# A change to a kernel

A Trainium2 kernel in Tile for eight cores. Each change is traced through the code before it is run; then its result is given, and at the end why.

## The inputs

From the reference program:

~~~python
kernel_name = 'mk_seq_preln_d1_jaxref_r8_926a77'
~~~

The reference program's inputs, by name, type and shape, before any split over the cores:

~~~text
L0_attn_hidden_states: bfloat16 [8, 512, 256]
L0_attn_wq: bfloat16 [256, 256]
L0_attn_wk: bfloat16 [256, 256]
L0_attn_wv: bfloat16 [256, 256]
L0_attn_wo: bfloat16 [256, 256]
L0_attn_rel_pos: bfloat16 [127, 8]
L0_ffn_w_gate_up: bfloat16 [2048, 256]
L0_ffn_w_proj: bfloat16 [256, 1024]
~~~

## The kernel

This version passes the check below.

~~~python
import math
import numpy as np
import ml_dtypes
import concourse.bass as bass
import concourse.tile as tile
from concourse import mybir
F32 = mybir.dt.float32
BF16 = mybir.dt.bfloat16
ALU = mybir.AluOpType
ACT = mybir.ActivationFunctionType
AX = mybir.AxisListType
ENG = mybir.EngineType
S = 512
D = 256
NH = 32
HD = 8
NJ = 8
SQ8 = math.sqrt(8.0)
KAPPA = 2.4
BAND = 252
ND = 4
BLOCKS = [(0, 256), (256, 128), (384, 128)]
GROUP = [list(range(8))]
def input_shard_spec():
    ax = ("core_a", "core_b", "hbm")
    return {
        "L0_attn_hidden_states": (ax, None, None),
        "L0_ffn_w_gate_up": (ax, None),
        "L0_ffn_w_proj": (None, ax),
    }
def _constants():
    q = np.arange(512)
    kc = np.zeros((128, 512), np.float32)
    sm = np.zeros((16, 640), np.float32)
    f = np.zeros((128, 388), np.float32)
    for g in range(4):
        kc[32 * g + 8:32 * g + 16] = -2.0
        kc[32 * g + 16:32 * g + 24] = 1.0
        for r in range(2):
            for c in range(4):
                kc[32 * g + 24 + 4 * r + c] = (q // 128) == c
    for kind in range(2):
        for r in range(2):
            for c in range(4):
                p = 8 * kind + 4 * r + c
                for g in range(4):
                    sm[p, 32 * g + 24 + 4 * r + c] = 1.0
                sm[p, 128:640] = (q < c * 128 - 62) if kind == 0 else (q > c * 128 + 189)
                f[p, 0] = float(r == 1)
                f[p, 1] = 1.0 if r == 0 else -1.0
    eye = np.concatenate([np.eye(128), np.eye(128)[::-1], kc], axis=1)
    f[:, 2] = np.where((np.arange(128) % 32) // 8 == 1, 0.0, -3e38)
    j = np.arange(380)
    f[np.clip(252 - j, 0, 126), 8 + j] = 1.0
    bf = ml_dtypes.bfloat16
    return sm.astype(bf), eye.astype(bf), f
def kernel(tc, ins, outs):
    nc = tc.nc
    V, A, T, G = nc.vector, nc.scalar, nc.tensor, nc.gpsimd
    x_in = ins["L0_attn_hidden_states"]
    out = outs[0]
    sm_np, eye_np, cf_np = _constants()
    sm_d = nc.inline_tensor(sm_np, name="csm")
    eye_d = nc.inline_tensor(eye_np, name="ceye")
    cf_d = nc.inline_tensor(cf_np, name="cf32")
    scrc_d = nc.inline_tensor(np.broadcast_to(eye_np[None, :, 256:768], (4, 128, 512)).copy(), name="cscr")
    scr_k = nc.dram_tensor("scr_k", [4, 128, S], BF16)
    scr_q = nc.dram_tensor("scr_q", [4, 128, S], BF16)
    brow_d = nc.dram_tensor("brow_scratch", [1, 384], BF16)
    with (
        tc.sbuf_pool(name="persist", bufs=1) as pp,
        tc.sbuf_pool(name="work", bufs=2) as wk,
        tc.sbuf_pool(name="epool", bufs=16) as ep,
        tc.psum_pool(name="ps_s", bufs=2) as ps,
        tc.psum_pool(name="ps_v", bufs=1) as pv,
        tc.psum_pool(name="ps_m", bufs=3) as pm,
        tc.manual_schedule(engines={ENG.PE, ENG.DVE, ENG.Activation, ENG.Pool, ENG.SP}),
    ):
        x = pp.tile([128, 4, D], BF16, name="x")
        wraw = {}
        def load_x(h):
            nc.sync.dma_start(out=x[:, 2 * h:2 * h + 2, :],
                              in_=x_in[0, 256 * h:256 * h + 256, :].rearrange("(t p) d -> p t d", p=128))
        def load_w(n, e):
            wraw[n] = pp.tile([128, 2, D], BF16, name="raw_" + n)
            e.dma_start(out=wraw[n][:], in_=ins["L0_attn_" + n][:, :].rearrange("(c p) d -> p c d", p=128))
        eye = pp.tile([128, 768], BF16, name="eye")
        cf = pp.tile([128, 388], F32, name="cf_sb")
        sm = pp.tile([16, 640], BF16, name="sm")
        rp = pp.tile([127, HD], BF16, name="rp")
        rp16 = pp.tile([16, HD], BF16, name="rp16")
        rpa = ins["L0_attn_rel_pos"][:, :]
        load_w("wk", nc.scalar)
        load_x(0)
        nc.scalar.dma_start(out=eye[:, 0:128], in_=eye_d[:, 0:128])
        load_w("wq", nc.sync)
        load_x(1)
        nc.sync.dma_start(out=rp16[0:8, :], in_=bass.AP(rpa.tensor, 126 * HD, [[0, 8], [1, HD]]))
        nc.sync.dma_start(out=rp16[8:16, :], in_=bass.AP(rpa.tensor, 0, [[0, 8], [1, HD]]))
        nc.sync.dma_start(out=cf[:, 0:8], in_=cf_d[:, 0:8])
        nc.sync.dma_start(out=sm[:], in_=sm_d[:, :])
        nc.sync.dma_start(out=eye[:, 128:768], in_=eye_d[:, 128:768])
        nc.sync.dma_start(out=rp[:], in_=ins["L0_attn_rel_pos"][:, :])
        nc.sync.dma_start(out=cf[:, 8:388], in_=cf_d[:, 8:388])
        load_w("wv", nc.sync)
        load_w("wo", nc.sync)
        wg = pp.tile([128, 2, D], BF16, name="wg")
        nc.sync.dma_start(out=wg[:], in_=ins["L0_ffn_w_gate_up"][:, :].rearrange("(c p) d -> p c d", p=128))
        wpj = pp.tile([128, 2, 128], BF16, name="wpj")
        nc.sync.dma_start(out=wpj[:], in_=ins["L0_ffn_w_proj"][:, :].rearrange("(c p) d -> p c d", p=128))
        ident = eye[:, 0:128]
        flip = eye[:, 128:256]
        kconst = eye[:, 256:768]
        lim = cf[:, 2:3]
        wz = pp.tile([128, 512], BF16, name="wz")
        V.memset(wz[:], 0.0)
        def warm(n):
            for _ in range(n):
                p = pv.tile([128, 512], F32, name="v")
                T.matmul(p[:], wz[:, 0:128], wz[:], start=True, stop=True)
        wqT = pp.tile([128, 2, ND, 4, 32], BF16, name="wqT")
        wkT = pp.tile([128, 2, ND, 4, 32], BF16, name="wkT")
        V.memset(wkT[:].bitcast(F32), 0.0)
        V.memset(wqT[:].bitcast(F32), 0.0)
        neghalf = pp.tile([128, 4], F32, name="neghalf")
        G.memset(neghalf[:], -0.5)
        half = pp.tile([128, 2], F32, name="half")
        G.memset(half[:], 0.5)
        erow = pp.tile([1, 384], BF16, name="erow")
        G.memset(erow[:], 0.0)
        vaug = pp.tile([128, 4, NH, 32], BF16, name="vaug")
        G.memset(vaug[:].rearrange("p t h d -> p (t h d)").bitcast(F32), 0.0)
        ones = pp.tile([128, 1], BF16, name="ones")
        def ln_stats(src, n, pre):
            st = wk.tile([128, n, 6], F32, name=pre + "st")
            mv = wk.tile([128, n, 2], F32, name=pre + "mv")
            ve = wk.tile([128, n], F32, name=pre + "ve")
            for t in range(n):
                V.bn_stats(out=st[:, t, :], in_=src[:, t, :])
            for t in range(n):
                V.bn_aggr(out=mv[:, t, :], in_=st[:, t, :])
            V.tensor_scalar(out=ve[:], in0=mv[:, :, 1], scalar1=1e-5, scalar2=None, op0=ALU.add)
            return mv, ve
        def ln_pow(ve, n, pre):
            rs = wk.tile([128, n], F32, name=pre + "rs")
            G.tensor_tensor(out=rs[:], in0=ve[:], in1=neghalf[:, 0:n], op=ALU.pow)
            return rs
        def ln_norm(src, n, dst, mv, rs):
            for t in range(n):
                V.tensor_scalar(out=dst[:, t, :], in0=src[:, t, :], scalar1=mv[:, t, 0:1],
                                scalar2=rs[:, t:t + 1], op0=ALU.subtract, op1=ALU.mult)
        def wtr(src):
            p = pm.tile([128, 2, D], BF16, name="m")
            for c in range(2):
                for o in range(2):
                    T.transpose(p[:, c, o * 128:(o + 1) * 128], src[:, o, c * 128:(c + 1) * 128], ident)
            return p
        def pad_copy(p, dst, o):
            A.copy(out=dst[:, :, :, :, o:o + 8].rearrange("p c j g d -> p c (j g) d"),
                   in_=p[:, :, 0:32 * ND].rearrange("p c (n d) -> p c n d", d=8))
        warm(8)
        xn = pp.tile([128, 4, D], BF16, name="xn")
        xnT = pp.tile([128, 2, S], BF16, name="xnT")
        sqs = wk.tile([128, 2, D], F32, name="sqs")
        kn = pp.tile([128, 2], F32, name="kn")
        for c in range(2):
            A.activation(out=sqs[:, c, :], in_=wraw["wk"][:, c, :], func=ACT.Square, accum_out=kn[:, c:c + 1])
        mv0, ve0 = ln_stats(x[:, 0:2, :], 2, "a")
        rs0 = ln_pow(ve0, 2, "a")
        G.tensor_tensor(out=kn[:], in0=kn[:], in1=half[:], op=ALU.pow)
        mv1, ve1 = ln_stats(x[:, 2:4, :], 2, "a")
        rs1 = ln_pow(ve1, 2, "a")
        G.memset(vaug[:, :, :, 8:9], 1.0)
        G.memset(ones[:], 1.0)
        fr = pp.tile([16, 1], F32, name="fr")
        V.tensor_reduce(out=fr[:], in_=rp16[:], axis=AX.X, op=ALU.add)
        V.tensor_scalar(out=fr[:], in0=fr[:], scalar1=SQ8 / HD, scalar2=None, op0=ALU.mult)
        ln_norm(x[:, 0:2, :], 2, xn[:, 0:2, :], mv0, rs0)
        fh = pp.tile([16, 1], BF16, name="fh")
        V.tensor_copy(out=fh[:], in_=fr[:])
        wqs = pp.tile([128, 2, D], BF16, name="raw_wqs")
        for c in range(2):
            V.tensor_scalar(out=wqs[:, c, :], in0=wraw["wq"][:, c, :], scalar1=kn[:, c:c + 1], scalar2=KAPPA,
                            op0=ALU.mult, op1=ALU.mult)
        fb = pp.tile([16, 1], F32, name="fb")
        V.tensor_tensor(out=fb[:], in0=fh[:], in1=cf[0:16, 1:2], op=ALU.mult)
        fs = pp.tile([16, 1], F32, name="fs")
        V.scalar_tensor_tensor(out=fs[:], in0=fr[:], scalar=cf[0:16, 0:1], in1=fb[:], op0=ALU.mult, op1=ALU.add)
        selT = pp.tile([16, 128], BF16, name="selT")
        V.tensor_scalar(out=selT[:], in0=sm[:, 0:128], scalar1=fs[:], scalar2=None, op0=ALU.mult)
        dense = pp.tile([128, 3, 2, 128], BF16, name="dense")
        pwk = wtr(wraw["wk"])
        pad_copy(pwk, wkT, 0)
        pwq = wtr(wraw["wq"])
        pad_copy(pwq, wqT, 0)
        def xtrans(h):
            xp = ps.tile([128, 2, 256], BF16, name="s")
            for t in range(2):
                for c in range(2):
                    T.transpose(xp[:, c, t * 128:(t + 1) * 128], xn[:, 2 * h + t, c * 128:(c + 1) * 128], ident)
            V.tensor_copy(out=xnT[:, :, 256 * h:256 * h + 256], in_=xp[:])
        warm(2)
        xtrans(0)
        ln_norm(x[:, 2:4, :], 2, xn[:, 2:4, :], mv1, rs1)
        pwqs = wtr(wqs)
        pad_copy(pwqs, wqT, 8)
        pad_copy(pwqs, wqT, 16)
        qconst = pp.tile([128, S], BF16, name="qconst")
        pqc = ps.tile([128, S], F32, name="s")
        T.matmul(pqc[:], selT[:], sm[:, 128:640], start=True, stop=True)
        A.copy(out=qconst[:], in_=pqc[:])
        A.copy(out=dense[:, 0], in_=pwk[:, :, 128:256])
        A.copy(out=dense[:, 1], in_=pwq[:, :, 128:256])
        A.copy(out=dense[:, 2], in_=pwqs[:, :, 128:256])
        warm(1)
        qa = [pp.tile([128, S], BF16, name=f"qa{j}") for j in range(NJ)]
        ka = [pp.tile([128, S], BF16, name=f"ka{j}") for j in range(NJ)]
        qd = pp.tile([128, 4, S], BF16, name="qd")
        nc.sync.dma_start(out=scr_k[:, :, :], in_=scrc_d[:, :, :])
        def proj_mm(j, isq, lo, n):
            w = (wqT if isq else wkT)
            p = pm.tile([128, n], F32, name="m")
            for c in range(2):
                T.matmul(p[:], w[:, c, j, :, :].rearrange("p g d -> p (g d)"), xnT[:, c, lo:lo + n],
                         start=(c == 0), stop=(c == 1))
            return p
        def proj_ev(p, j, isq, lo, n):
            if isq:
                V.scalar_tensor_tensor(out=qa[j][:, lo:lo + n], in0=p[:], scalar=lim, in1=qconst[:, lo:lo + n],
                                       op0=ALU.max, op1=ALU.add)
            else:
                V.tensor_tensor(out=ka[j][:, lo:lo + n], in0=p[:], in1=kconst[:, lo:lo + n], op=ALU.add)
        band = pp.tile([128, BAND], BF16, name="band")
        bandr = pp.tile([128, BAND], BF16, name="bandr")
        wvT = pp.tile([128, 2, D], BF16, name="wvT")
        woT = pp.tile([128, 2, D], BF16, name="woT")
        ctxn = pp.tile([128, 4, D], BF16, name="ctxn")
        rcs = pp.tile([128, 4, NJ, 4, 1], F32, name="rcs")
        h1 = pp.tile([128, 4, D], F32, name="h1")
        wall = pp.tile([128, 8, 768], BF16, name="wall")
        class Grp:
            pass
        units = []
        for b, (q0, Q) in enumerate(BLOCKS):
            for j in range(NJ):
                g = Grp()
                g.b, g.q0, g.Q, g.j, g.es = b, q0, Q, j, {}
                nch = 512 // Q
                for cp in range(4 // nch):
                    for gp in range(2):
                        units.append((g, gp, [cp * nch + k for k in range(nch)]))
                g.last = len(units) - 1
        NU = len(units)
        stiles = {}
        def qk(u, dummy=0):
            g, gp, cs = units[u]
            sp = ps.tile([128, 2, len(cs), g.Q], F32, name="s")
            if dummy:
                spf = sp[:].rearrange("p a b q -> p (a b q)")
                T.matmul(spf[:, 0:dummy], wz[:, 0:128], wz[:, 0:dummy], start=True, stop=True)
            for ci, c in enumerate(cs):
                for gg in range(2):
                    h = gp * 2 + gg
                    T.matmul(sp[:, gg, ci, :], ka[g.j][32 * h:32 * h + 32, c * 128:(c + 1) * 128],
                             qa[g.j][32 * h:32 * h + 32, g.q0:g.q0 + g.Q], start=True, stop=True,
                             tile_position=(32 * h, 0))
            stiles[u] = sp
        def expu(u):
            g, gp, cs = units[u]
            e = ep.tile([128, 2, len(cs), g.Q], BF16, name="e")
            A.activation(out=e[:], in_=stiles.pop(u)[:], func=ACT.Exp, scale=1.0 / SQ8)
            for ci, c in enumerate(cs):
                g.es[gp, c] = (e, ci)
        def bandu(u):
            g, gp, cs = units[u]
            e = g.es[gp, cs[0]][0]
            for ci, c in enumerate(cs):
                lo, hi = max(g.q0, c * 128 - 62), min(g.q0 + g.Q, c * 128 + 190)
                if lo < hi:
                    xo = lo - (c * 128 - 62)
                    ee = e[:, :, ci, lo - g.q0:hi - g.q0]
                    eng = G if hi - lo < 100 else V
                    eng.tensor_tensor(out=ee, in0=ee, in1=band[:, None, xo:xo + hi - lo].broadcast_to([128, 2, hi - lo]),
                                      op=ALU.mult)
        def pvc(g, c):
            if c == 0:
                g.po = pv.tile([128, g.Q], F32, name="v")
            for hh in range(4):
                e, ci = g.es[hh // 2, c]
                T.matmul(g.po[32 * hh:32 * hh + 32, :], vaug[:, c, 4 * g.j + hh, :], e[:, hh % 2, ci, :],
                         start=(c == 0), stop=(c == 3), tile_position=(0, 32 * hh))
            if c == 3:
                g.cu = wk.tile([128, g.Q], BF16, name="cu")
                V.tensor_copy(out=g.cu[:], in_=g.po[:])
        def ctx_t(g):
            ntt = g.Q // 128
            g.pt = pm.tile([128, ntt, 4, 32], BF16, name="m")
            for t in range(ntt):
                T.transpose(g.pt[:, t, :, :].rearrange("p g d -> p (g d)"), g.cu[:, t * 128:(t + 1) * 128], ident)
        def ctx_n(g):
            ntt, t0 = g.Q // 128, g.q0 // 128
            rc = rcs[:, t0:t0 + ntt, g.j, :, :]
            V.reciprocal(out=rc, in_=g.pt[:, :, :, 8:9])
            V.tensor_tensor(out=ctxn[:, t0:t0 + ntt, g.j * 32:(g.j + 1) * 32].rearrange("p t (g d) -> p t g d", g=4),
                            in0=g.pt[:, :, :, 0:8], in1=rc.broadcast_to([128, ntt, 4, 8]), op=ALU.mult)
        def scr_rows(t, off):
            return bass.AP(t, off * S, [[32 * S, 16], [S, 8], [1, S]])
        def dense_mm(i):
            p = pm.tile([128, S], F32, name="m")
            for c in range(2):
                T.matmul(p[:], dense[:, i, c, :], xnT[:, c, :], start=(c == 0), stop=(c == 1))
            return p
        def dense_ev(p, i):
            V.tensor_copy(out=qd[:, i, :], in_=p[:])
            if i == 2:
                V.tensor_scalar(out=qd[:, 3, :], in0=qd[:, 2, :], scalar1=0.0, scalar2=None, op0=ALU.max)
            for src, dst, off in {0: [(0, scr_k, 0)], 1: [(1, scr_q, 0)], 2: [(2, scr_q, 16), (3, scr_q, 8)]}[i]:
                nc.sync.dma_start(out=scr_rows(dst, off), in_=qd[:, src, :])
            if i != 1:
                for j in range(ND, NJ):
                    nc.sync.dma_start(out=(ka if i == 0 else qa)[j][:], in_=(scr_k if i == 0 else scr_q)[j - ND, :, :])
        def qkproj():
            nc.sync.dma_start(out=bass.AP(scr_q, 24 * S, [[S, 8], [32 * S, 16], [1, S]]),
                              in_=qconst[24:32, None, :].broadcast_to([8, 16, S]))
            seq = [(j, isq) for j in range(1, ND) for isq in (False, True)]
            ev = None
            for j, isq in seq:
                if ev:
                    proj_ev(*ev)
                ev = (proj_mm(j, isq, 0, 512), j, isq, 0, 512)
                yield 1024
            proj_ev(*ev)
            ev = None
            for i in (1, 2, 0):
                if ev:
                    dense_ev(*ev)
                ev = (dense_mm(i), i)
                yield 1024
            dense_ev(*ev)
            yield 0
        def vproj():
            ev = None
            for t in range(5):
                if ev:
                    V.tensor_copy(out=vaug[:, t - 1, :, 0:8], in_=ev[:].rearrange("p (h d) -> p h d", d=8))
                if t < 4:
                    ev = pm.tile([128, D], F32, name="m")
                    for c in range(2):
                        T.matmul(ev[:], xnT[:, c, t * 128:(t + 1) * 128], wvT[:, c, :], start=(c == 0), stop=(c == 1))
                    yield 512
            yield 0
        def ffn_weights():
            q_ = {}
            for nm, src, n in (("g", wg, 512), ("p", wpj, 256)):
                ng = n // 64
                w3 = src[:].rearrange("p c (g e) -> p (c g) e", e=64)
                sm_ = wk.tile([128, ng], F32, name="qsm")
                V.tensor_reduce(out=sm_[:], in_=w3, axis=AX.X, op=ALU.add, apply_absolute_value=True)
                yield 0
                sc = wk.tile([128, ng], BF16, name="qsc")
                V.tensor_scalar(out=sc[:], in0=sm_[:], scalar1=1.0 / 64, scalar2=None, op0=ALU.mult)
                V.tensor_scalar(out=sc[:], in0=sc[:], scalar1=1e-8, scalar2=None, op0=ALU.max)
                hp = wk.tile([128, ng], F32, name="qhp")
                V.tensor_scalar(out=hp[:], in0=sc[:], scalar1=0.5, scalar2=None, op0=ALU.mult)
                hn = wk.tile([128, ng], F32, name="qhn")
                V.tensor_scalar(out=hn[:], in0=sc[:], scalar1=-0.5, scalar2=None, op0=ALU.mult)
                yield 0
                ma = wk.tile([128, ng, 64], BF16, name="qma")
                mb = wk.tile([128, ng, 64], BF16, name="qmb")
                bc = lambda t: t[:].rearrange("p (g o) -> p g o", o=1).broadcast_to([128, ng, 64])
                V.tensor_tensor(out=ma[:], in0=w3, in1=bc(hp), op=ALU.is_gt)
                yield 0
                V.tensor_tensor(out=mb[:], in0=w3, in1=bc(hn), op=ALU.is_lt)
                yield 0
                G.tensor_tensor(out=ma[:], in0=ma[:], in1=mb[:], op=ALU.subtract)
                yield 0
                G.tensor_tensor(out=ma[:], in0=ma[:], in1=bc(sc), op=ALU.mult)
                yield 0
                G.tensor_tensor(out=mb[:], in0=ma[:], in1=w3, op=ALU.subtract)
                yield 0
                wq = wk.tile([128, ng, 64], BF16, name="qw" + nm)
                G.tensor_tensor(out=wq[:], in0=w3, in1=mb[:], op=ALU.add)
                yield 0
                q_[nm] = wq[:].rearrange("p g e -> p (g e)")
            yield 0
            yield 0
            pk = pp.tile([128, 768], BF16, name="pk")
            p = pm.tile([128, 768], BF16, name="m")
            for c in range(2):
                for o in range(2):
                    T.transpose(p[:, c * 256 + o * 128:c * 256 + (o + 1) * 128],
                                q_["g"][:, o * 256 + c * 128:o * 256 + (c + 1) * 128], ident)
            for o in range(2):
                T.transpose(p[:, 512 + o * 128:512 + (o + 1) * 128], q_["p"][:, o * 128:(o + 1) * 128], ident)
            yield 768
            V.tensor_copy(out=pk[:], in_=p[:])
            with tc.collective(replica_groups=GROUP, shared_outs=[wall[:]], sems=1) as cc:
                (recv,) = cc.sems
                inc = cc.remote_dma_broadcast_einops(wall[:], pk[:], remote_sem=recv, repeat="R p f -> S p R f")
                cc.wait_inc(recv, inc, acquire=[wall[:]])
            yield 0
            p = wtr(wraw["wo"])
            yield 512
            V.tensor_copy(out=woT[:], in_=p[:])
            yield 0
        def post(b):
            q0, Q = BLOCKS[b]
            ntt, t0 = Q // 128, q0 // 128
            cT = wk.tile([128, 2, Q], BF16, name="cT")
            p = pm.tile([128, 2, Q], BF16, name="m")
            for t in range(ntt):
                for c in range(2):
                    T.transpose(p[:, c, t * 128:(t + 1) * 128], ctxn[:, t0 + t, c * 128:(c + 1) * 128], ident)
            yield 2 * Q
            V.tensor_copy(out=cT[:], in_=p[:])
            yield 0
            ao = pm.tile([128, ntt, D], F32, name="m")
            for t in range(ntt):
                for c in range(2):
                    T.matmul(ao[:, t, :], cT[:, c, t * 128:(t + 1) * 128], woT[:, c, :], start=(c == 0), stop=(c == 1))
            yield 4 * Q
            hh = h1[:, t0:t0 + ntt, :]
            V.tensor_tensor(out=hh, in0=ao[:], in1=x[:, t0:t0 + ntt, :], op=ALU.add)
            mv, ve = ln_stats(hh, ntt, "b")
            rs = ln_pow(ve, ntt, "b")
            yield 0
            yield 0
            hn = wk.tile([128, ntt, D], BF16, name="hn")
            ln_norm(hh, ntt, hn, mv, rs)
            yield 0
            hnT = wk.tile([128, 2, Q], BF16, name="hnT")
            p = pm.tile([128, 2, Q], BF16, name="m")
            for t in range(ntt):
                for c in range(2):
                    T.transpose(p[:, c, t * 128:(t + 1) * 128], hn[:, t, c * 128:(c + 1) * 128], ident)
            yield 2 * Q
            V.tensor_copy(out=hnT[:], in_=p[:])
            yield 0
            hT = wk.tile([128, 8, Q], BF16, name="hT")
            hs = wk.tile([128, 8, Q], BF16, name="hs")
            def act(i, gu):
                th = wk.tile([128, Q], F32, name="th")
                A.activation(out=th[:], in_=gu[:, 0, :], func=ACT.Tanh, scale=0.5)
                a = wk.tile([128, Q], F32, name="aa")
                V.scalar_tensor_tensor(out=a[:], in0=th[:], scalar=1.0, in1=gu[:, 0, :], op0=ALU.add, op1=ALU.mult)
                V.tensor_tensor(out=hT[:, i, :], in0=a[:], in1=gu[:, 1, :], op=ALU.mult)
                G.tensor_tensor(out=hs[:, i, :], in0=hT[:, i, :], in1=hT[:, i, :], op=ALU.mult)
            prev = None
            for i in range(9):
                if prev is not None:
                    act(i - 1, prev)
                if i < 8:
                    prev = pm.tile([128, 2, Q], F32, name="m")
                    for u in range(2):
                        for c in range(2):
                            T.matmul(prev[:, u, :],
                                     wall[:, u * 4 + i // 2, c * 256 + (i % 2) * 128:c * 256 + (i % 2) * 128 + 128],
                                     hnT[:, c, :], start=(c == 0), stop=(c == 1))
                    yield 4 * Q
            yield 0
            yp = pm.tile([128, ntt, D], F32, name="m")
            ss = pm.tile([128, ntt], F32, name="m")
            for t in range(ntt):
                for i in range(8):
                    T.matmul(yp[:, t, :], hT[:, i, t * 128:(t + 1) * 128], wall[:, i, 512:768], start=(i == 0), stop=(i == 7))
                    if i == 3:
                        yield 1024
                yield 1024
            for t in range(ntt):
                for i in range(8):
                    T.matmul(ss[:, t:t + 1], hs[:, i, t * 128:(t + 1) * 128], ones[:], start=(i == 0), stop=(i == 7))
            yield 0
            ms = wk.tile([128, ntt], F32, name="ms")
            V.tensor_scalar(out=ms[:], in0=ss[:], scalar1=1.0 / 1024, scalar2=4 * 1.1920929e-07, op0=ALU.mult, op1=ALU.add)
            rs = wk.tile([128, ntt], F32, name="rs2")
            G.tensor_tensor(out=rs[:], in0=ms[:], in1=neghalf[:, 0:ntt], op=ALU.pow)
            yield 0
            res = pp.tile([128, ntt * D], BF16, name=f"res{b}")
            for t in range(ntt):
                V.scalar_tensor_tensor(out=res[:, t * D:(t + 1) * D], in0=yp[:, t, :], scalar=rs[:, t:t + 1], in1=hh[:, t, :],
                                       op0=ALU.mult, op1=ALU.add)
            ga = pp.tile([128, 8, ntt * D], BF16, name=f"ga{b}")
            with tc.collective(replica_groups=GROUP, shared_outs=[ga[:]], sems=1) as cc:
                (recv,) = cc.sems
                inc = cc.remote_dma_broadcast_einops(ga[:], res[:], remote_sem=recv, repeat="R p f -> S p R f")
                cc.wait_inc(recv, inc, acquire=[ga[:]])
            for t in range(ntt):
                nc.sync.dma_start(
                    out=out[:, q0 + t * 128:q0 + (t + 1) * 128, :].rearrange("r p d -> p r d"),
                    in_=ga[:, :, t * D:(t + 1) * D])
            yield 0
        pk0 = proj_mm(0, False, 0, 256)
        proj_ev(pk0, 0, False, 0, 256)
        pq0 = proj_mm(0, True, 0, 256)
        proj_ev(pq0, 0, True, 0, 256)
        xtrans(1)
        qk(0)
        qk(1)
        pk1 = proj_mm(0, False, 256, 256)
        proj_ev(pk1, 0, False, 256, 256)
        pq1 = proj_mm(0, True, 256, 256)
        proj_ev(pq1, 0, True, 256, 256)
        def band_a():
            r = pp.tile([127, 1], F32, name="r")
            V.tensor_reduce(out=r[:], in_=rp[:], axis=AX.X, op=ALU.add)
            rrow = pm.tile([1, 380], F32, name="m")
            T.matmul(rrow[:], r[:], cf[0:127, 8:388], start=True, stop=True)
            A.activation(out=erow[:, 0:380], in_=rrow[:], func=ACT.Exp, scale=1.0 / HD)
            nc.sync.dma_start(out=brow_d[:, :], in_=erow[:])
            nc.sync.dma_start(out=bandr[:], in_=bass.AP(brow_d, 0, [[1, 128], [1, BAND]]))
        def band_b():
            bandp = pm.tile([128, BAND], F32, name="m")
            T.matmul(bandp[:], flip, bandr[:], start=True, stop=True)
            V.tensor_copy(out=band[:], in_=bandp[:])
        def wv_t():
            p = wtr(wraw["wv"])
            V.tensor_copy(out=wvT[:], in_=p[:])
        band_a()
        wv_t()
        def pull(gens):
            n = 0
            while gens:
                try:
                    n += next(gens[0])
                    return n
                except StopIteration:
                    gens.pop(0)
            return n
        fa, fb_, posts = [qkproj()], [vproj()], []
        sched = {}
        def at(u, fn):
            sched.setdefault(u, []).append(fn)
        pend = []
        WARMCOLS = 320
        BSTART = 4
        def finish_group(u, g):
            pvc(g, 3)
            at(u + 1, lambda: ctx_t(g))
            at(u + 2, lambda: ctx_n(g))
            if g.j == NJ - 1:
                at(u + 3, lambda: posts.append(post(g.b)))
        bq = 0
        u = 0
        while u < NU or pend or any(k >= u for k in sched):
            cols = 0
            if u < NU:
                expu(u)
            if u == BSTART:
                band_b()
            while u >= BSTART and bq < min(u, NU):
                bandu(bq)
                bq += 1
            if pend and pend[0][0] <= u:
                pend.pop(0)[1](u)
            for fn in sched.pop(u, []):
                fn()
            if u < 2 or u % 4 != 3:
                cols += pull(fa)
            if u >= 6 and not fb_ and u < 8:
                fb_.append(ffn_weights())
            cols += pull(fb_)
            if len(posts) > 1:
                pull(posts[1:2])
            cols += pull(posts)
            if u + 2 < NU:
                qk(u + 2, WARMCOLS - cols if cols < WARMCOLS - 128 else 0)
            if u < NU and u == units[u][0].last:
                g = units[u][0]
                if g.Q == 256:
                    s0 = u + 2
                    for c in range(3):
                        pend.append((s0 if g.j else u + 5, lambda u, g=g, c=c: pvc(g, c)))
                    pend.append((s0, lambda u, g=g: finish_group(u, g)))
                else:
                    pend.append((u + 2, lambda u, g=g: (pvc(g, 0), pvc(g, 1))))
                    pend.append((u + 3, lambda u, g=g: (pvc(g, 2), finish_group(u, g))))
            u += 1
        while fa or fb_ or posts:
            pull(fa)
            pull(fb_)
            pull(posts)
~~~

## The check

Each version is built for the chip and then run in the instruction-level simulator with its race detector on. The run must end, and the outputs must be finite and agree with the reference within bounds. A version can fail by a data race, a semaphore race, a deadlock, NaN or inf, wrong values, a read of memory that it has not written, or a refusal by the build. The simulator fills memory that was never written with NaN and refuses most reads of bytes that still belong to an earlier tile. Tile gives a tile its slot at its first write; tiles of one tag take their slots in the order in which the code first writes them, while other ready work may be reordered; a deadlock over slots is found when the kernel is built. The race detector takes semaphore waits and drains, with what follows from them, as order. Queue order serves between TensorE's matmuls and transposes, except in the row-tile case below; on another engine it does not order a compute instruction's write after an earlier compute instruction's read, whatever the distance. It also counts as data races, when nothing orders them, two engines on one PSUM bank and 32-partition quadrant, reads included; two matmuls from different row tiles of one tiling mode into one bank and quadrant; and two Pool instructions in which different Q7 cores both read or both write the same 16 partitions, the cores being counted from each operand's start partition. A wait on an engine's compute instruction covers its earlier compute instructions. Most reads of SBUF or PSUM bytes last written under another tensor's name are refused, padding included.

## Change 1, to the kernel above

~~~diff
--- before.py
+++ after.py
@@ -32,7 +32,7 @@
     q = np.arange(512)
     kc = np.zeros((128, 512), np.float32)
     sm = np.zeros((16, 640), np.float32)
-    f = np.zeros((128, 388), np.float32)
+    f = np.zeros((128, 8), np.float32)
     for g in range(4):
         kc[32 * g + 8:32 * g + 16] = -2.0
         kc[32 * g + 16:32 * g + 24] = 1.0
@@ -48,10 +48,11 @@
                 sm[p, 128:640] = (q < c * 128 - 62) if kind == 0 else (q > c * 128 + 189)
                 f[p, 0] = float(r == 1)
                 f[p, 1] = 1.0 if r == 0 else -1.0
-    eye = np.concatenate([np.eye(128), np.eye(128)[::-1], kc], axis=1)
+    j = np.arange(380)
+    sel = np.zeros((128, 380), np.float32)
+    sel[np.clip(252 - j, 0, 126), j] = 1.0
+    eye = np.concatenate([np.eye(128), np.eye(128)[::-1], kc, sel], axis=1)
     f[:, 2] = np.where((np.arange(128) % 32) // 8 == 1, 0.0, -3e38)
-    j = np.arange(380)
-    f[np.clip(252 - j, 0, 126), 8 + j] = 1.0
     bf = ml_dtypes.bfloat16
     return sm.astype(bf), eye.astype(bf), f
 def kernel(tc, ins, outs):
@@ -70,7 +71,7 @@
     with (
         tc.sbuf_pool(name="persist", bufs=1) as pp,
         tc.sbuf_pool(name="work", bufs=2) as wk,
-        tc.sbuf_pool(name="epool", bufs=16) as ep,
+        tc.sbuf_pool(name="epool", bufs=18) as ep,
         tc.psum_pool(name="ps_s", bufs=2) as ps,
         tc.psum_pool(name="ps_v", bufs=1) as pv,
         tc.psum_pool(name="ps_m", bufs=3) as pm,
@@ -84,24 +85,24 @@
         def load_w(n, e):
             wraw[n] = pp.tile([128, 2, D], BF16, name="raw_" + n)
             e.dma_start(out=wraw[n][:], in_=ins["L0_attn_" + n][:, :].rearrange("(c p) d -> p c d", p=128))
-        eye = pp.tile([128, 768], BF16, name="eye")
-        cf = pp.tile([128, 388], F32, name="cf_sb")
+        eye = pp.tile([128, 1148], BF16, name="eye")
+        cf = pp.tile([128, 8], F32, name="cf_sb")
         sm = pp.tile([16, 640], BF16, name="sm")
         rp = pp.tile([127, HD], BF16, name="rp")
         rp16 = pp.tile([16, HD], BF16, name="rp16")
         rpa = ins["L0_attn_rel_pos"][:, :]
         load_w("wk", nc.scalar)
         load_x(0)
-        nc.scalar.dma_start(out=eye[:, 0:128], in_=eye_d[:, 0:128])
+        nc.sync.dma_start(out=eye[:, 0:128], in_=eye_d[:, 0:128])
         load_w("wq", nc.sync)
         load_x(1)
+        nc.sync.dma_start(out=rp[:], in_=rpa)
+        nc.sync.dma_start(out=eye[:, 768:1148], in_=eye_d[:, 768:1148])
         nc.sync.dma_start(out=rp16[0:8, :], in_=bass.AP(rpa.tensor, 126 * HD, [[0, 8], [1, HD]]))
         nc.sync.dma_start(out=rp16[8:16, :], in_=bass.AP(rpa.tensor, 0, [[0, 8], [1, HD]]))
-        nc.sync.dma_start(out=cf[:, 0:8], in_=cf_d[:, 0:8])
+        nc.sync.dma_start(out=cf[:], in_=cf_d[:, :])
         nc.sync.dma_start(out=sm[:], in_=sm_d[:, :])
         nc.sync.dma_start(out=eye[:, 128:768], in_=eye_d[:, 128:768])
-        nc.sync.dma_start(out=rp[:], in_=ins["L0_attn_rel_pos"][:, :])
-        nc.sync.dma_start(out=cf[:, 8:388], in_=cf_d[:, 8:388])
         load_w("wv", nc.sync)
         load_w("wo", nc.sync)
         wg = pp.tile([128, 2, D], BF16, name="wg")
@@ -115,8 +116,8 @@
         wz = pp.tile([128, 512], BF16, name="wz")
         V.memset(wz[:], 0.0)
         def warm(n):
+            p = pv.tile([128, 512], F32, name="v")
             for _ in range(n):
-                p = pv.tile([128, 512], F32, name="v")
                 T.matmul(p[:], wz[:, 0:128], wz[:], start=True, stop=True)
         wqT = pp.tile([128, 2, ND, 4, 32], BF16, name="wqT")
         wkT = pp.tile([128, 2, ND, 4, 32], BF16, name="wkT")
@@ -129,7 +130,6 @@
         erow = pp.tile([1, 384], BF16, name="erow")
         G.memset(erow[:], 0.0)
         vaug = pp.tile([128, 4, NH, 32], BF16, name="vaug")
-        G.memset(vaug[:].rearrange("p t h d -> p (t h d)").bitcast(F32), 0.0)
         ones = pp.tile([128, 1], BF16, name="ones")
         def ln_stats(src, n, pre):
             st = wk.tile([128, n, 6], F32, name=pre + "st")
@@ -158,7 +158,7 @@
         def pad_copy(p, dst, o):
             A.copy(out=dst[:, :, :, :, o:o + 8].rearrange("p c j g d -> p c (j g) d"),
                    in_=p[:, :, 0:32 * ND].rearrange("p c (n d) -> p c n d", d=8))
-        warm(8)
+        warm(6)
         xn = pp.tile([128, 4, D], BF16, name="xn")
         xnT = pp.tile([128, 2, S], BF16, name="xnT")
         sqs = wk.tile([128, 2, D], F32, name="sqs")
@@ -168,51 +168,66 @@
         mv0, ve0 = ln_stats(x[:, 0:2, :], 2, "a")
         rs0 = ln_pow(ve0, 2, "a")
         G.tensor_tensor(out=kn[:], in0=kn[:], in1=half[:], op=ALU.pow)
-        mv1, ve1 = ln_stats(x[:, 2:4, :], 2, "a")
-        rs1 = ln_pow(ve1, 2, "a")
-        G.memset(vaug[:, :, :, 8:9], 1.0)
-        G.memset(ones[:], 1.0)
-        fr = pp.tile([16, 1], F32, name="fr")
-        V.tensor_reduce(out=fr[:], in_=rp16[:], axis=AX.X, op=ALU.add)
-        V.tensor_scalar(out=fr[:], in0=fr[:], scalar1=SQ8 / HD, scalar2=None, op0=ALU.mult)
+        r = pp.tile([127, 1], F32, name="r")
+        V.tensor_reduce(out=r[:], in_=rp[:], axis=AX.X, op=ALU.add)
+        st1 = wk.tile([128, 2, 6], F32, name="st1")
+        V.bn_stats(out=st1[:, 0, :], in_=x[:, 2, :])
+        rh = pp.tile([127, 2], BF16, name="rh")
+        V.tensor_copy(out=rh[:, 0:1], in_=r[:])
         ln_norm(x[:, 0:2, :], 2, xn[:, 0:2, :], mv0, rs0)
-        fh = pp.tile([16, 1], BF16, name="fh")
-        V.tensor_copy(out=fh[:], in_=fr[:])
+        V.tensor_tensor(out=rh[:, 1:2], in0=r[:], in1=rh[:, 0:1], op=ALU.subtract)
         wqs = pp.tile([128, 2, D], BF16, name="raw_wqs")
         for c in range(2):
             V.tensor_scalar(out=wqs[:, c, :], in0=wraw["wq"][:, c, :], scalar1=kn[:, c:c + 1], scalar2=KAPPA,
                             op0=ALU.mult, op1=ALU.mult)
-        fb = pp.tile([16, 1], F32, name="fb")
-        V.tensor_tensor(out=fb[:], in0=fh[:], in1=cf[0:16, 1:2], op=ALU.mult)
-        fs = pp.tile([16, 1], F32, name="fs")
-        V.scalar_tensor_tensor(out=fs[:], in0=fr[:], scalar=cf[0:16, 0:1], in1=fb[:], op0=ALU.mult, op1=ALU.add)
-        selT = pp.tile([16, 128], BF16, name="selT")
-        V.tensor_scalar(out=selT[:], in0=sm[:, 0:128], scalar1=fs[:], scalar2=None, op0=ALU.mult)
+        fr = pp.tile([16, 1], F32, name="fr")
+        V.tensor_reduce(out=fr[:], in_=rp16[:], axis=AX.X, op=ALU.add)
         dense = pp.tile([128, 3, 2, 128], BF16, name="dense")
         pwk = wtr(wraw["wk"])
         pad_copy(pwk, wkT, 0)
         pwq = wtr(wraw["wq"])
         pad_copy(pwq, wqT, 0)
-        def xtrans(h):
+        A.copy(out=dense[:, 0], in_=pwk[:, :, 128:256])
+        A.copy(out=dense[:, 1], in_=pwq[:, :, 128:256])
+        rrow = ps.tile([1, 380], F32, name="s")
+        for i in range(2):
+            T.matmul(rrow[:], rh[:, i:i + 1], eye[0:127, 768:1148], start=(i == 0), stop=(i == 1))
+        A.activation(out=erow[:, 0:380], in_=rrow[:], func=ACT.Exp, scale=1.0 / HD)
+        nc.sync.dma_start(out=brow_d[:, :], in_=erow[:])
+        bandr = pp.tile([128, BAND], BF16, name="bandr")
+        nc.sync.dma_start(out=bandr[:], in_=bass.AP(brow_d, 0, [[1, 128], [1, BAND]]))
+        def xtr_mm(h):
             xp = ps.tile([128, 2, 256], BF16, name="s")
             for t in range(2):
                 for c in range(2):
                     T.transpose(xp[:, c, t * 128:(t + 1) * 128], xn[:, 2 * h + t, c * 128:(c + 1) * 128], ident)
-            V.tensor_copy(out=xnT[:, :, 256 * h:256 * h + 256], in_=xp[:])
-        warm(2)
-        xtrans(0)
-        ln_norm(x[:, 2:4, :], 2, xn[:, 2:4, :], mv1, rs1)
+            return xp
+        xp0 = xtr_mm(0)
+        V.tensor_scalar(out=fr[:], in0=fr[:], scalar1=SQ8 / HD, scalar2=None, op0=ALU.mult)
+        V.tensor_copy(out=xnT[:, :, 0:256], in_=xp0[:])
+        warm(1)
         pwqs = wtr(wqs)
+        fh = pp.tile([16, 1], BF16, name="fh")
+        V.tensor_copy(out=fh[:], in_=fr[:])
+        V.bn_stats(out=st1[:, 1, :], in_=x[:, 3, :])
+        fb = pp.tile([16, 1], F32, name="fb")
+        V.tensor_tensor(out=fb[:], in0=fh[:], in1=cf[0:16, 1:2], op=ALU.mult)
+        mv1 = wk.tile([128, 2, 2], F32, name="mv1")
+        for t in range(2):
+            V.bn_aggr(out=mv1[:, t, :], in_=st1[:, t, :])
+        fs = pp.tile([16, 1], F32, name="fs")
+        V.scalar_tensor_tensor(out=fs[:], in0=fr[:], scalar=cf[0:16, 0:1], in1=fb[:], op0=ALU.mult, op1=ALU.add)
+        ve1 = wk.tile([128, 2], F32, name="ve1")
+        V.tensor_scalar(out=ve1[:], in0=mv1[:, :, 1], scalar1=1e-5, scalar2=None, op0=ALU.add)
+        rs1 = ln_pow(ve1, 2, "c")
+        selT = pp.tile([16, 128], BF16, name="selT")
+        V.tensor_scalar(out=selT[:], in0=sm[:, 0:128], scalar1=fs[:], scalar2=None, op0=ALU.mult)
         pad_copy(pwqs, wqT, 8)
         pad_copy(pwqs, wqT, 16)
+        G.memset(vaug[:].rearrange("p t h d -> p (t h d)").bitcast(F32), 0.0)
+        G.memset(vaug[:, :, :, 8:9], 1.0)
+        G.memset(ones[:], 1.0)
         qconst = pp.tile([128, S], BF16, name="qconst")
-        pqc = ps.tile([128, S], F32, name="s")
-        T.matmul(pqc[:], selT[:], sm[:, 128:640], start=True, stop=True)
-        A.copy(out=qconst[:], in_=pqc[:])
-        A.copy(out=dense[:, 0], in_=pwk[:, :, 128:256])
-        A.copy(out=dense[:, 1], in_=pwq[:, :, 128:256])
-        A.copy(out=dense[:, 2], in_=pwqs[:, :, 128:256])
-        warm(1)
         qa = [pp.tile([128, S], BF16, name=f"qa{j}") for j in range(NJ)]
         ka = [pp.tile([128, S], BF16, name=f"ka{j}") for j in range(NJ)]
         qd = pp.tile([128, 4, S], BF16, name="qd")
@@ -231,7 +246,6 @@
             else:
                 V.tensor_tensor(out=ka[j][:, lo:lo + n], in0=p[:], in1=kconst[:, lo:lo + n], op=ALU.add)
         band = pp.tile([128, BAND], BF16, name="band")
-        bandr = pp.tile([128, BAND], BF16, name="bandr")
         wvT = pp.tile([128, 2, D], BF16, name="wvT")
         woT = pp.tile([128, 2, D], BF16, name="woT")
         ctxn = pp.tile([128, 4, D], BF16, name="ctxn")
@@ -322,22 +336,17 @@
         def qkproj():
             nc.sync.dma_start(out=bass.AP(scr_q, 24 * S, [[S, 8], [32 * S, 16], [1, S]]),
                               in_=qconst[24:32, None, :].broadcast_to([8, 16, S]))
-            seq = [(j, isq) for j in range(1, ND) for isq in (False, True)]
+            steps = [("d", 1, False), ("d", 1, True), ("x", 0, 0), ("x", 1, 0), ("x", 2, 0)]
+            steps += [("d", j, isq) for j in range(2, ND) for isq in (False, True)]
             ev = None
-            for j, isq in seq:
+            for kind, a_, b_ in steps + [(None, 0, 0)]:
                 if ev:
-                    proj_ev(*ev)
-                ev = (proj_mm(j, isq, 0, 512), j, isq, 0, 512)
+                    ev()
+                if kind == "d":
+                    ev = (lambda p, j, q: lambda: proj_ev(p, j, q, 0, 512))(proj_mm(a_, b_, 0, 512), a_, b_)
+                elif kind == "x":
+                    ev = (lambda p, i: lambda: dense_ev(p, i))(dense_mm(a_), a_)
                 yield 1024
-            proj_ev(*ev)
-            ev = None
-            for i in (1, 2, 0):
-                if ev:
-                    dense_ev(*ev)
-                ev = (dense_mm(i), i)
-                yield 1024
-            dense_ev(*ev)
-            yield 0
         def vproj():
             ev = None
             for t in range(5):
@@ -491,32 +500,31 @@
             yield 0
         pk0 = proj_mm(0, False, 0, 256)
         proj_ev(pk0, 0, False, 0, 256)
+        pqc = ps.tile([128, S], F32, name="s")
+        T.matmul(pqc[:], selT[:], sm[:, 128:640], start=True, stop=True)
+        A.copy(out=qconst[:], in_=pqc[:])
+        A.copy(out=dense[:, 2], in_=pwqs[:, :, 128:256])
+        warm(1)
         pq0 = proj_mm(0, True, 0, 256)
         proj_ev(pq0, 0, True, 0, 256)
-        xtrans(1)
+        ln_norm(x[:, 2:4, :], 2, xn[:, 2:4, :], mv1, rs1)
         qk(0)
         qk(1)
+        xp1 = pm.tile([128, 2, 256], BF16, name="m")
+        for t in range(2):
+            for c in range(2):
+                T.transpose(xp1[:, c, t * 128:(t + 1) * 128], xn[:, 2 + t, c * 128:(c + 1) * 128], ident)
+        V.tensor_copy(out=xnT[:, :, 256:512], in_=xp1[:])
+        pwv = wtr(wraw["wv"])
+        V.tensor_copy(out=wvT[:], in_=pwv[:])
         pk1 = proj_mm(0, False, 256, 256)
         proj_ev(pk1, 0, False, 256, 256)
         pq1 = proj_mm(0, True, 256, 256)
         proj_ev(pq1, 0, True, 256, 256)
-        def band_a():
-            r = pp.tile([127, 1], F32, name="r")
-            V.tensor_reduce(out=r[:], in_=rp[:], axis=AX.X, op=ALU.add)
-            rrow = pm.tile([1, 380], F32, name="m")
-            T.matmul(rrow[:], r[:], cf[0:127, 8:388], start=True, stop=True)
-            A.activation(out=erow[:, 0:380], in_=rrow[:], func=ACT.Exp, scale=1.0 / HD)
-            nc.sync.dma_start(out=brow_d[:, :], in_=erow[:])
-            nc.sync.dma_start(out=bandr[:], in_=bass.AP(brow_d, 0, [[1, 128], [1, BAND]]))
         def band_b():
             bandp = pm.tile([128, BAND], F32, name="m")
             T.matmul(bandp[:], flip, bandr[:], start=True, stop=True)
             V.tensor_copy(out=band[:], in_=bandp[:])
-        def wv_t():
-            p = wtr(wraw["wv"])
-            V.tensor_copy(out=wvT[:], in_=p[:])
-        band_a()
-        wv_t()
         def pull(gens):
             n = 0
             while gens:
@@ -541,6 +549,7 @@
                 at(u + 3, lambda: posts.append(post(g.b)))
         bq = 0
         u = 0
+        acc = 0
         while u < NU or pend or any(k >= u for k in sched):
             cols = 0
             if u < NU:
@@ -550,30 +559,39 @@
             while u >= BSTART and bq < min(u, NU):
                 bandu(bq)
                 bq += 1
+            did_pv = False
             if pend and pend[0][0] <= u:
                 pend.pop(0)[1](u)
+                did_pv = True
             for fn in sched.pop(u, []):
                 fn()
-            if u < 2 or u % 4 != 3:
+            if u == 6:
+                fb_.append(ffn_weights())
+            cols += pull(fa)
+            if u < 3:
                 cols += pull(fa)
-            if u >= 6 and not fb_ and u < 8:
-                fb_.append(ffn_weights())
             cols += pull(fb_)
-            if len(posts) > 1:
-                pull(posts[1:2])
-            cols += pull(posts)
+            if not did_pv or u >= NU:
+                cols += pull(posts)
+                cols += pull(posts)
+                if len(posts) > 1 or u >= NU:
+                    cols += pull(posts)
+            acc = acc - 600 + cols
+            acc = min(acc, 1200)
             if u + 2 < NU:
-                qk(u + 2, WARMCOLS - cols if cols < WARMCOLS - 128 else 0)
+                d = 0
+                if acc < -200:
+                    d = min(512, -acc // 64 * 64)
+                    acc += d
+                qk(u + 2, d)
             if u < NU and u == units[u][0].last:
                 g = units[u][0]
                 if g.Q == 256:
-                    s0 = u + 2
-                    for c in range(3):
-                        pend.append((s0 if g.j else u + 5, lambda u, g=g, c=c: pvc(g, c)))
-                    pend.append((s0, lambda u, g=g: finish_group(u, g)))
+                    s0 = u + 3
+                    pend.append((s0 if g.j else u + 5, lambda u, g=g: (pvc(g, 0), pvc(g, 1))))
+                    pend.append((s0 + 2, lambda u, g=g: (pvc(g, 2), finish_group(u, g))))
                 else:
-                    pend.append((u + 2, lambda u, g=g: (pvc(g, 0), pvc(g, 1))))
-                    pend.append((u + 3, lambda u, g=g: (pvc(g, 2), finish_group(u, g))))
+                    pend.append((u + 3, lambda u, g=g: (pvc(g, 0), pvc(g, 1), pvc(g, 2), finish_group(u, g))))
             u += 1
         while fa or fb_ or posts:
             pull(fa)
~~~

### Trace

1. The diff, in its order.
 - `_constants`: `f` shrinks to [128, 8]. The selector moves to `sel`, and `eye` grows to 128+128+512+380 = 1148 bf16 columns.
 - `epool`: 16 to 18 slots of tag `e`.
 - Loads: `cf` is [128, 8]; `rp` and `eye[:, 768:1148]` are loaded early, on SP.
 - `warm`: one tile of tag `v` per call.
 - Prologue: the `vaug` memset and `ones` go later. The second LN half is split into `st1`, `mv1`, `ve1`, `crs`. `rh` [127, 2] bf16 is new, and `rrow` moves to tag `s`. `xtrans` is split. `dense` copies, `pqc` and `qconst` are reordered.
 - `qkproj`: the dense steps come before j = 2, 3.
 - Main loop: pulls, dummy columns and `pend` timings change.

2. Constants. `sel[np.clip(252 - j, 0, 126), j]` equals the old columns at offset 8. `scrc_d` slices `eye_np[None, :, 256:768]`, still `kc`. Remaining reads of `cf` use columns 0, 1 and 2. The DMAs write `eye` 0:128, 128:768 and 768:1148, so all columns are covered under one name. Indices agree.

3. The new `rrow`. `r` is fp32. `rh[:, 0:1]` is its bf16 rounding, and `rh[:, 1:2]` is `r` minus that, both inputs in SBUF starting at partition 0. Two matmuls with lhsT [127, 1] and rhs [127, 380] accumulate with start on i = 0 and stop on i = 1. Is precision lost? High plus low carries about 16 bits, and `sel` holds exact ones, so Exp sees an error far below bf16 rounding. `erow[:, 380:384]` is still written by the Pool memset. `bandr` reaches at most 127+251 = 378. Values hold.

4. PSUM tag `s` has two slots, of two banks each. First writes in order: `rrow`, `xp0`, `pqc`, qk(0), qk(1). `pqc` needs `rrow` free (the ScalarE Exp) or `xp0` free (the VectorE copy), both written earlier. qk(0) and qk(1) need the `xp0` copy and the `qconst` copy. Can the engines form a cycle? TensorE order is pwk, pwq, rrow, xp0, warm, pwqs, pk0, pqc, warm, pq0, qk(0), qk(1), xp1. `rrow` needs both columns of `rh`, and VectorE writes the second after `ln_norm` and before the `xnT` copy. `pqc` needs `selT`, which precedes proj_ev(pk0) on VectorE. proj_ev(pq0) needs `qconst`, copied after `pqc`. Every wait points to an earlier line; no cycle.

5. Tag `m`, three one-bank slots. pwk, pwq and pwqs fill them. pk0 needs pwk gone: its last reader, `A.copy(out=dense[:, 0], ...)`, now precedes `rrow`. pq0 can take the slot of pwq, finished with by the `dense[:, 1]` copy, or that of pk0. xp1 needs another: the `dense[:, 2]` copy of pwqs, or the evacuations of pk0 and pq0, all precede it. pwv, pk1 and pq1 are evacuated at once.

6. Moved memsets. Is `vaug` read or filled before its zeroing? The memset of all columns, then of column 8, is written before the loop. vproj writes 0:8 later and `pvc` reads later still. Both memsets start at partition 0, so each Q7 core stays on its own 16 partitions. Tile semaphores order the VectorE copies after them. `ones` is first read in `post`.

7. Second LN half. `st1[:, 0, :]` and `st1[:, 1, :]` are both written before the two bn_aggr. `ve1` comes before `ln_pow(ve1, 2, "c")`, and `ln_norm` follows `rs1`. xp1 reads `xn[:, 2 + t]` for t = 0, 1. `xnT` 256:512 is written before pk1, before vproj and before the 512-wide `proj_mm`. qk(0) and qk(1) use key chunks 0, 1 and queries 0:256, so only 0:256 is needed.

8. `qkproj`. There are nine steps plus one closing trip, and step i is evacuated on pull i+2. Pulls per u are 2, 2, 2, 1, 1, 1, 1. The j = 1 evacuations fall on pulls 2 and 3, by u = 1; qk(4) is emitted at u = 2. j = 2 ends on pull 8 at u = 4; qk(8) comes at u = 6. j = 3 ends on pull 10 at u = 6; qk(12) comes at u = 10. Does the new order 0, 1, 2 load `qa` too early? Loads of `qa[4..7]` happen at i == 2, after offset 0 (i = 1), offsets 16 and 8 (i = 2) and offset 24 (generator start). `ka` loads follow the `scr_k` constant and offset 0. The lambdas bind p and the index by argument. Complete.

9. `pend`. Group 0 (last = 3) is due at 8 and 8, popped at 8 and 9. Group 1 is due at 10 and 12; group 7 (last = 31) at 34 and 36. The first Q = 128 group (last = 33) is due at 36, popped at 37; the next (last = 35) at 38. The order is FIFO, so `g.po` with one slot always has its `cu` copy emitted before the next group's first `pvc`. Bands are applied through unit u-1 before the `pvc` of units at most u-3. The final group pops at 66 and its post is appended at 69, inside the loop condition.

10. Tag `e`. A Q = 256 group frees its four tiles at last+5, after expu(last+5), so about 9 to 13 tiles are live, below 18. Each is 2 KiB; growth is 4 KiB. The large persistent tiles come to about 100 KiB, the work pool to about 40 and `e` to 36, well under 208 KiB.

11. Tag `m` in the loop. At u = 4: one fa tile, one vproj tile and `bandp`, three in all, with `bandp` evacuated at once. vproj is done at u = 4. ffn_weights starts at u = 6, 22 yields, ending at u = 27, so `wall` and `woT` precede the first post at u = 39. In a post, `act(i - 1, prev)` is emitted before the next `prev`, so one tile is carried. The worst moment is `yp`, `ss` and `g.pt`: three. Only the first post advances, so a second adds none. Could three pulls between ctx_t and ctx_n ask for the slot of `pt`? Slots come from a free pool, and the tiles drawn there release by VectorE work already emitted, so two slots suffice.

12. Dummy columns. `min(512, -acc // 64 * 64)` gives 192 to 512 columns, 2 KiB at most: one bank, the gg = 0 half. It is a full 128-row matmul, while the following score matmuls are 32-row tiles with start=True that overwrite it. The race rule concerns different row tiles of one tiling mode; this is two modes, so TensorE queue order serves. The Trainium skill keeps matmuls in program order. Within `sp`, the two heads fall in separate banks (512 fp32 each).

13. `warm` rewriting one tile: TensorE writes only, same full-array tile, never read. It closes on queue order.

14. Weighing. No certain fault was found. The riskiest new accesses are the scratch-row reads into `qa`, closed by `if i != 1` after the step order 0, 1, 2, and the `m` slots with `yp`, `ss` and `pt`, closed by the count of three. What remains is the slot allocator and tight interleaving. The forecast is a pass.

Verdict before the run: it passes the check (chance of passing: 86 in 100).

### Result

The version passed the check.

## Why change 1 passed

A near version deadlocked:

~~~text
concourse.bass_interp.DeadlockException: Deadlock detected!
Tile m_275 (needed by I-276, InstMatmult from kernel.py::237) is waiting for a slot of tag 'm' (without tag= or offset=, a tile's tag is its name) of pool 'ps_m' (bufs=3); all of that tag's slots are held by m_195, m_201, m_223.
If the tiles on a line above must be live at the same time, raise bufs= for their tag or give some of them another tag.
Core 0, ins I-277, InstMatmult from kernel.py::237 deadlocked waiting for instruction I-276, InstMatmult from kernel.py::237 to start in instruction I-277
[cut]
~~~

From that version to this one:

~~~diff
--- before.py
+++ after.py
@@ -188,4 +188,6 @@
         pwq = wtr(wraw["wq"])
         pad_copy(pwq, wqT, 0)
+        A.copy(out=dense[:, 0], in_=pwk[:, :, 128:256])
+        A.copy(out=dense[:, 1], in_=pwq[:, :, 128:256])
         rrow = ps.tile([1, 380], F32, name="s")
         for i in range(2):
@@ -502,6 +504,5 @@
         T.matmul(pqc[:], selT[:], sm[:, 128:640], start=True, stop=True)
         A.copy(out=qconst[:], in_=pqc[:])
-        for i, pw in enumerate((pwk, pwq, pwqs)):
-            A.copy(out=dense[:, i], in_=pw[:, :, 128:256])
+        A.copy(out=dense[:, 2], in_=pwqs[:, :, 128:256])
         warm(1)
         pq0 = proj_mm(0, True, 0, 256)
@@ -568,6 +569,8 @@
                 fb_.append(ffn_weights())
             cols += pull(fa)
+            if u < 3:
+                cols += pull(fa)
+            cols += pull(fb_)
             if not did_pv or u >= NU:
-                cols += pull(fb_)
                 cols += pull(posts)
                 cols += pull(posts)
~~~

The tight place is the pool `ps_m`: three slots for tag `m`. `pwk`, `pwq` and `pwqs` take all three, and `pk0 = proj_mm(0, False, 0, 256)` is the fourth tile, so its matmul needs one of them released.

In this version `A.copy(out=dense[:, 0], in_=pwk[:, :, 128:256])` and its `pwq` twin stand right after `pad_copy(pwq, wqT, 0)`. They wait only for transposes already issued, so two slots come free without help from `pk0`.

The near version made those last reads in a loop after `pqc` and `A.copy(out=qconst[:], in_=pqc[:])`. The `pqc` matmul stands behind `pk0` on TensorE, and the `dense` copies stand behind the `qconst` copy on ScalarE. `pk0` waited for a slot, the slot for the copies, the copies for `qconst`, and that for `pqc`. The message fits: m_275 waits while m_195, m_201 and m_223 hold every slot, and I-277 waits for I-276. Line 237 of the near version is the `T.matmul` of `proj_mm`, two lines above its place here. With tiles and instructions numbered together in code order, counting on from `pwk` as 195 gives `pwq` 201, `pwqs` 223 and `pk0` 275, so I-276 and I-277 are the two matmuls of `pk0`.

That a tile takes its slot at its first write is in the check's text; that it keeps the slot until all its accesses are done is Tile's release rule. The other differing hunk, which changes the pulls, lies after this point; whether it matters alone is not run.

On a chip. No chip run of this version is shown, and a pass in the simulator leaves that open.

The trace in hindsight. The forecast was right. Step 5 decided it, naming the `dense[:, 0]` copy that now precedes `rrow`; step 4 gave the TensorE order.

Step 8 holds, with its steps counted from 0: the (2, True) step is number 6, and its evacuation comes with pull 8, at u = 4.

Step 11 rested its free-pool claim on unprinted allocator behaviour; step 10 estimated its totals. The pass settles both doubts for the simulator build. Step 10 is also wrong on tag `e`, on the safe side: for every Q = 256 group after the first, `pvc(g, 1)` at last+3 is the last read of two of the four tiles, so not all four wait for last+5, and in code order at most nine are live (units 0 to 8, at u = 8), not 9 to 13.

To carry over. When a prologue is reordered around a tag with few slots, check that the last reader of at least one held tile does not queue behind work that follows, on TensorE, the matmul waiting for that slot.
